# Whole ViT tower (patch embedding, causal 16-head attention, expert-choice MoE) as one hand-synchronised Bass kernel

A Trainium2 kernel in raw Bass, reviewed for correctness before it was run.

## The reference

~~~python
import numpy as np
import jax
import jax.numpy as jnp
def _softmax(x, axis=-1):
    return jax.nn.softmax(x, axis=axis)
def _gelu(x):
    return jax.nn.gelu(x, approximate=True)
def _silu(x):
    return jax.nn.silu(x)
def _sigmoid(x):
    return jax.nn.sigmoid(x)
def _layernorm(x, axis=-1, eps=1e-05):
    m = jnp.mean(x, axis=axis, keepdims=True)
    v = jnp.var(x, axis=axis, keepdims=True)
    return (x - m) / jnp.sqrt(v + eps)
def _scatter_add(tgt, idx, src, axis=0):
    return tgt.at[idx].add(src)
def _segment_sum(src, seg, n):
    return jax.ops.segment_sum(src, seg, n)
kernel_name = 'mk_vit_tower_cls_d1_tok_img1024_r4_31ead9'
def setup_inputs(seed: int=0):
    np.random.seed(seed)
    _w = jnp.asarray
    def _rec_inputs():
        import jax
        import jax.numpy as jnp
        _rk = jax.random.key(seed)
        x = -0.00016672 + 0.999947 * jax.random.normal(jax.random.fold_in(_rk, 1), (16, 3, 96, 96), jnp.float32)
        cls_tok = 0.02 * jax.random.normal(jax.random.fold_in(_rk, 5), (1, 1, 256), jnp.float32)
        return (x, cls_tok)
    x, cls_tok = _rec_inputs()
    def _L0_tok_setup():
        import jax, jax.numpy as jnp
        import numpy as np
        B, C, H, W = (64, 3, 96, 96)
        P = 16
        HP, WP = (H // P, W // P)
        N = HP * WP
        F = C * P * P
        D = 256
        key = jax.random.key(seed)
        k1, k2, k3, k4, k5 = jax.random.split(key, 5)
        data = jax.random.normal(k1, (B, C, H, W), dtype=jnp.float32)
        lim = 1.0 / np.sqrt(F)
        W_lin = jax.random.uniform(k2, (D, F), minval=-lim, maxval=lim, dtype=jnp.float32)
        b_lin = jax.random.uniform(k3, (D,), minval=-lim, maxval=lim, dtype=jnp.float32)
        class_token = jax.random.normal(k4, (1, 1, D), dtype=jnp.float32)
        position_embeddings = jax.random.normal(k5, (1, N + 1, D), dtype=jnp.float32)
        return {'data': data, 'W_lin': W_lin, 'b_lin': b_lin, 'class_token': class_token, 'position_embeddings': position_embeddings}
    _L0_tok_all = _L0_tok_setup()
    _L0_tok_in = {k: v for k, v in _L0_tok_all.items() if k in ('W_lin', 'b_lin', 'class_token', 'position_embeddings')}
    del _L0_tok_all
    def _L0_attn_setup():
        import jax, jax.numpy as jnp
        import numpy as np
        B, T, EMB, HEADS = (4, 512, 256, 16)
        CHUNK = EMB // HEADS
        key = jax.random.key(seed)
        kx, kq, kk, kv, ku = jax.random.split(key, 5)
        s = CHUNK ** (-0.5)
        return {'x': jax.random.normal(kx, (B, T, EMB), jnp.float32), 'Wq': jax.random.normal(kq, (CHUNK, CHUNK), jnp.float32) * s, 'Wk': jax.random.normal(kk, (CHUNK, CHUNK), jnp.float32) * s, 'Wv': jax.random.normal(kv, (CHUNK, CHUNK), jnp.float32) * s, 'Wu': jax.random.normal(ku, (EMB, EMB), jnp.float32) * EMB ** (-0.5), 'bu': jnp.zeros((EMB,), jnp.float32)}
    _L0_attn_all = _L0_attn_setup()
    _L0_attn_in = {k: v for k, v in _L0_attn_all.items() if k in ('Wq', 'Wk', 'Wv', 'Wu', 'bu')}
    del _L0_attn_all
    def _L0_ffn_setup():
        import jax, jax.numpy as jnp
        import numpy as np
        DIM = 256
        NUM_EXPERTS = 8
        HIDDEN = 1024
        CAP_FACTOR = 2.0
        B, S = (4, 512)
        key = jax.random.key(seed)
        ks = jax.random.split(key, 6)
        scale_r = 1.0 / np.sqrt(DIM)
        scale_1 = 1.0 / np.sqrt(DIM)
        scale_2 = 1.0 / np.sqrt(HIDDEN)
        return {'x': jax.random.normal(ks[0], (B, S, DIM), dtype=jnp.float32), 'router_w': jax.random.uniform(ks[1], (NUM_EXPERTS, DIM), jnp.float32, -scale_r, scale_r), 'w1': jax.random.uniform(ks[2], (NUM_EXPERTS, DIM, HIDDEN), jnp.float32, -scale_1, scale_1), 'b1': jax.random.uniform(ks[3], (NUM_EXPERTS, HIDDEN), jnp.float32, -scale_1, scale_1), 'w2': jax.random.uniform(ks[4], (NUM_EXPERTS, HIDDEN, DIM), jnp.float32, -scale_2, scale_2), 'b2': jax.random.uniform(ks[5], (NUM_EXPERTS, DIM), jnp.float32, -scale_2, scale_2)}
    _L0_ffn_all = _L0_ffn_setup()
    _L0_ffn_in = {k: v for k, v in _L0_ffn_all.items() if k in ('router_w', 'w1', 'b1', 'w2', 'b2')}
    del _L0_ffn_all
    return {'x': x, 'cls_tok': cls_tok, 'L0_tok_W_lin': _L0_tok_in['W_lin'], 'L0_tok_b_lin': _L0_tok_in['b_lin'], 'L0_tok_class_token': _L0_tok_in['class_token'], 'L0_tok_position_embeddings': _L0_tok_in['position_embeddings'], 'L0_attn_Wq': _L0_attn_in['Wq'], 'L0_attn_Wk': _L0_attn_in['Wk'], 'L0_attn_Wv': _L0_attn_in['Wv'], 'L0_attn_Wu': _L0_attn_in['Wu'], 'L0_attn_bu': _L0_attn_in['bu'], 'L0_ffn_router_w': _L0_ffn_in['router_w'], 'L0_ffn_w1': _L0_ffn_in['w1'], 'L0_ffn_b1': _L0_ffn_in['b1'], 'L0_ffn_w2': _L0_ffn_in['w2'], 'L0_ffn_b2': _L0_ffn_in['b2']}
def reference(x, cls_tok, L0_tok_W_lin, L0_tok_b_lin, L0_tok_class_token, L0_tok_position_embeddings, L0_attn_Wq, L0_attn_Wk, L0_attn_Wv, L0_attn_Wu, L0_attn_bu, L0_ffn_router_w, L0_ffn_w1, L0_ffn_b1, L0_ffn_w2, L0_ffn_b2):
    import jax
    import jax.numpy as jnp
    def _L0_tok_ref(data, W_lin, b_lin, class_token, position_embeddings):
        import jax, jax.numpy as jnp
        import numpy as np
        B, C, H, W = (64, 3, 96, 96)
        P = 16
        HP, WP = (H // P, W // P)
        N = HP * WP
        F = C * P * P
        D = 256
        b = data.shape[0]
        x = data.reshape(b, C, HP, P, WP, P)
        x = x.transpose(0, 2, 4, 1, 3, 5).reshape(b, N, F)
        x = jnp.einsum('bnf,df->bnd', x, W_lin) + b_lin
        cls = jnp.broadcast_to(class_token, (b, 1, D))
        out = jnp.concatenate([cls, x], axis=1) + position_embeddings
        return out
    def _L0_attn_ref(x, Wq, Wk, Wv, Wu, bu):
        import jax, jax.numpy as jnp
        import numpy as np
        B, T, EMB, HEADS = (4, 512, 256, 16)
        CHUNK = EMB // HEADS
        b, t, d = x.shape
        h = HEADS
        c = d // h
        xh = x.reshape(b, t, h, c)
        scale = d ** (-0.25)
        q = jnp.einsum('bthc,oc->btho', xh, Wq) * scale
        k = jnp.einsum('bthc,oc->btho', xh, Wk) * scale
        v = jnp.einsum('bthc,oc->btho', xh, Wv)
        scores = jnp.einsum('bihc,bjhc->bhij', q, k)
        i = jnp.arange(t)[:, None]
        j = jnp.arange(t)[None, :]
        scores = jnp.where(j > i, -jnp.inf, scores)
        attn = jax.nn.softmax(scores, axis=-1)
        y = jnp.einsum('bhij,bjhc->bihc', attn, v).reshape(b, t, d)
        return y @ Wu.T + bu
    def _L0_ffn_ref(x, router_w, w1, b1, w2, b2):
        import jax, jax.numpy as jnp
        import numpy as np
        DIM = 256
        NUM_EXPERTS = 8
        HIDDEN = 1024
        CAP_FACTOR = 2.0
        B, S = (4, 512)
        Bz, Sz, Dz = x.shape
        E = router_w.shape[0]
        capacity = max(1, int(Sz * CAP_FACTOR / E) + 1)
        scores = jax.nn.softmax(jnp.einsum('bsd,ed->bse', x, router_w), axis=-1)
        scores_t = jnp.swapaxes(scores, 1, 2)
        gate_vals, sel_idx = jax.lax.top_k(scores_t, capacity)
        b_idx = jnp.arange(Bz)[:, None, None]
        tokens = x[b_idx, sel_idx]
        h = jnp.einsum('becd,edh->bech', tokens, w1) + b1[None, :, None, :]
        h = jax.nn.gelu(h, approximate=False)
        y = jnp.einsum('bech,ehd->becd', h, w2) + b2[None, :, None, :]
        gated = y * gate_vals[..., None]
        out = jnp.zeros_like(x).at[b_idx, sel_idx].add(gated)
        return out
    h = _L0_tok_ref(x, L0_tok_W_lin, L0_tok_b_lin, L0_tok_class_token, L0_tok_position_embeddings)
    h = jnp.concatenate([jnp.broadcast_to(cls_tok, (h.shape[0], 1, h.shape[2])), h], axis=1)
    h = h + _L0_attn_ref(_layernorm(h, axis=-1), L0_attn_Wq, L0_attn_Wk, L0_attn_Wv, L0_attn_Wu, L0_attn_bu)
    h = h + _L0_ffn_ref(_layernorm(h, axis=-1), L0_ffn_router_w, L0_ffn_w1, L0_ffn_b1, L0_ffn_w2, L0_ffn_b2)
    return h
_drawn_inputs = setup_inputs
def setup_inputs(seed=0):
    import zlib
    import numpy as np
    out = dict(_drawn_inputs(seed))
    spreads = {'L0_attn_bu': (0.0, 0.1)}
    factors = {'L0_ffn_b1': 8.0, 'L0_ffn_b2': 8.0}
    for name, (base, spread) in spreads.items():
        noise = np.random.default_rng([zlib.crc32(name.encode()), seed]).standard_normal(out[name].shape)
        drawn = base * np.exp(spread * noise) if base else spread * noise
        out[name] = jnp.asarray(drawn.astype(out[name].dtype))
    for name, factor in factors.items():
        out[name] = (out[name] * factor).astype(out[name].dtype)
    return out
~~~

## The kernel

A first version; none has passed the check yet.

The kernel runs the full block for 16 images of 38 tokens on one core, with five engine programs ordered only by explicit semaphores. Tokens are handled in six groups of up to three images, and attention in eight pairs of images with the batch split at partition 64. The causal mask is put in PSUM by a bf16 matmul. V is tripled and masked so that three heads share one product, and a ones column gives the softmax sums. Expert choice is a top-10 search on 128 (image, expert) rows; gather and scatter are matmuls with 0/1 and gated selection matrices, while expert weights stream through four buffers.

~~~python
from contextlib import ExitStack
import concourse.bass as bass
from concourse import mybir
B, C_IN, IMG, PATCH = 16, 3, 96, 16
D, HEADS, HC = 256, 16, 16
NPATCH = (IMG // PATCH) ** 2
S = NPATCH + 2
TOK = B * S
F = C_IN * PATCH * PATCH
KF = F // 128
E, HID = 8, 1024
NH = HID // 128
CAP = max(1, int(S * 2.0 / E) + 1)
SLOTS = B * CAP
GB = 3
GT = GB * S
G = -(-B // GB)
GTP = G * GT
PAIRS = B // 2
UNITS = G // 2
QPAD = TOK + 64 - S
POS = 18
TRIPLES = POS // 3
VC = HC + 1
NBUF = 4
MASKED = -1e30
C_ID, C_KM, C_M3, C_PAT, C_ZM, C_D38, C_LM, C_E8, C_I64 = 0, 128, 132, 148, 178, 181, 219, 237, 245
C_CM = C_I64 + 64
C_END = C_CM + 8 * S
def rows(g):
    return min(GT, TOK - g * GT)
def pics(g):
    return min(GB, B - g * GB)
def tower(nc, xp, wl, rows_a, rows_b, bd, wu, bu, rw, w1, b1, w2, b2, consts, out):
    fp32, bf16 = mybir.dt.float32, mybir.dt.bfloat16
    ALU, ACT, AX = mybir.AluOpType, mybir.ActivationFunctionType, mybir.AxisListType
    with ExitStack() as ctx:
        def sb(name, shape, dt=fp32):
            return ctx.enter_context(nc.sbuf_tensor(name, shape, dt))
        def sem(name):
            return ctx.enter_context(nc.semaphore(name))
        const = sb("const", [128, C_END])
        ident = const[:, C_ID:C_ID + 128]
        constb = sb("constb", [128, C_END - C_E8], bf16)
        e8b = constb[:, 0:8]
        id64b = constb[:, C_I64 - C_E8:C_I64 - C_E8 + 64]
        causalb = constb[:, C_CM - C_E8:C_CM - C_E8 + 8 * S]
        xps = sb("xps", [128, KF * TOK])
        wls = sb("wls", [128, KF, D])
        add_a = sb("add_a", [128, D])
        add_b = sb("add_b", [128, D])
        bds = sb("bds", [128, 3, 128])
        wus = sb("wus", [128, 2, D])
        bus = sb("bus", [128, D])
        rws = sb("rws", [128, 2, E])
        b1s = sb("b1s", [128, E * NH])
        b2s = sb("b2s", [128, E * 2])
        w1s = sb("w1s", [128, NBUF, 2, HID])
        w2s = sb("w2s", [128, NBUF, NH, D])
        h = sb("h", [128, G, D])
        hb = sb("hb", [128, G, D])
        xn = sb("xn", [128, G, D])
        stat = sb("stat", [128, G, 6])
        mv = sb("mv", [128, G, 2])
        ve = sb("ve", [128, G])
        lnv = sb("lnv", [128, G])
        r0 = sb("r0", [128, G])
        nt = sb("nt", [128, G, 2])
        rstd = sb("rstd", [128, G])
        xnT = sb("xnT", [128, 2, GTP])
        qT = sb("qT", [128, 2, QPAD])
        kf = sb("kf", [128, 2, 2, 2 * GT])
        km = sb("km", [128, 2, 4, TOK])
        vb = sb("vb", [128, 2, 2, HEADS, VC])
        mx = sb("mx", [128, 2, HEADS])
        pr = sb("pr", [128, 2, POS, S])
        pT = sb("pT", [128, 2, TRIPLES, 128])
        rs = sb("rs", [128, 2, HEADS])
        ys = sb("ys", [128, 2, HEADS, HC])
        yT = sb("yT", [128, 2, TOK])
        rmax = sb("rmax", [128, G])
        lsh = sb("lsh", [128, G, E])
        lex = sb("lex", [128, G, E])
        rsum = sb("rsum", [128, G])
        rrec = sb("rrec", [128, G])
        sc = sb("sc", [128, G, E])
        zr = sb("zr", [128, G, 128])
        rv = sb("rv", [128, S])
        rv2 = sb("rv2", [128, S])
        top = sb("top", [128, 2, 8])
        isgt = sb("isgt", [128, S])
        ngt = sb("ngt", [128, 1])
        iseq = sb("iseq", [128, S])
        ceq = sb("ceq", [128, S])
        fits = sb("fits", [128, S])
        picked = sb("picked", [128, S])
        cpick = sb("cpick", [128, S])
        slot = sb("slot", [128, S])
        lall = sb("lall", [128, G * GB, S], bf16)
        shared = sb("shared", [128, 2 * B * GT])
        xn3 = shared[:, :].rearrange("p (c b r) -> p c b r", c=2, b=B)
        sel = shared[:, 0:G * E * GB * CAP].rearrange("p (g s) -> p g s", g=G)
        selg = shared[:, G * E * GB * CAP:2 * G * E * GB * CAP].rearrange("p (g s) -> p g s", g=G)
        sgT = sb("sgT", [128, 2, G, GT])
        tokT = sb("tokT", [128, 2, E, SLOTS])
        gT = km[:].rearrange("p c m t -> p (c m t)")[:, 0:2 * NH * SLOTS].rearrange("p (b k s) -> p b k s", b=2, k=NH)
        yeT = xps[:, 0:2 * E * SLOTS].rearrange("p (c q s) -> p c q s", c=2, q=2)
        yq = wls
        ob = hb
        bank = [ctx.enter_context(nc.psum_tensor(f"bank{i}", [128, 512], fp32)) for i in range(8)]
        in_wl, in_const, in_rows, in_bd, in_wu, in_bu, in_rw, in_b = (
            sem(n) for n in ("in_wl", "in_const", "in_rows", "in_bd", "in_wu", "in_bu", "in_rw", "in_b"))
        in_xp = [sem(f"in_xp{g}") for g in range(G)]
        in_w1 = [sem(f"in_w1_{i}") for i in range(NBUF)]
        in_w2 = [sem(f"in_w2_{i}") for i in range(NBUF)]
        (constb_ready, rows_ready, fills_done, hb_done, selg_done, xn3_done) = (
            sem(n) for n in ("constb_ready", "rows_ready", "fills_done", "hb_done", "selg_done", "xn3_done"))
        (patch_done, xnt_ps, q_ps, k_ps, v_ps, s_ps, pt_ps, pv_ps, yt_ps, o_ps, logit_ps, route_ps, slot_ps,
         gather_ps, sgt_ps, f1_ps, f2_ps, yq_ps, sc_ps) = (
            sem(n) for n in ("patch_done", "xnt_ps", "q_ps", "k_ps", "v_ps", "s_ps", "pt_ps", "pv_ps", "yt_ps",
                             "o_ps", "logit_ps", "route_ps", "slot_ps", "gather_ps", "sgt_ps", "f1_ps", "f2_ps",
                             "yq_ps", "sc_ps"))
        (h_done, stats_done, mv_done, ve_done, nt_done, rstd_done, xn_done, km_done, vb_done, mx_done, sub_done,
         rs_done, y_done, soft_done, lsh_done, sc_done, z_done, topk_done, lall_done, sel_done, sgt_done, ye_done,
         ob_done) = (
            sem(n) for n in ("h_done", "stats_done", "mv_done", "ve_done", "nt_done", "rstd_done", "xn_done",
                             "km_done", "vb_done", "mx_done", "sub_done", "rs_done", "y_done", "soft_done",
                             "lsh_done", "sc_done", "z_done", "topk_done", "lall_done", "sel_done", "sgt_done",
                             "ye_done", "ob_done"))
        (ln_done, r0_done, xnt_done, q_done, k_done, exp_done, pt_done, yt_done, lex_done, gather_act,
         gather_dve, gelu_done, yq_act, yq_dve) = (
            sem(n) for n in ("ln_done", "r0_done", "xnt_done", "q_done", "k_done", "exp_done", "pt_done", "yt_done",
                             "lex_done", "gather_act", "gather_dve", "gelu_done", "yq_act", "yq_dve"))
        stored = sem("stored")
        def yq_bank(q, g):
            return 6 if q == 0 else g % 4
        def sc_bank(q, g):
            return 7 if q == 0 else 6 + g % 2
        block = ctx.enter_context(nc.Block())
        @block.sync
        def _(sp):
            sp.dma_start(wls[:], wl).then_inc(in_wl, 16)
            for g in range(G):
                a = KF * GT * g
                sp.dma_start(xps[:, a:a + KF * rows(g)], xp[:, a:a + KF * rows(g)]).then_inc(in_xp[g], 16)
            for e in range(E):
                if e >= NBUF:
                    sp.wait_ge(f1_ps, NH * (e - NBUF + 1))
                sp.dma_start(w1s[:, e % NBUF, :, :], w1[e, :, :, :]).then_inc(in_w1[e % NBUF], 16)
                if e >= NBUF:
                    sp.wait_ge(f2_ps, 2 * (e - NBUF + 1))
                sp.dma_start(w2s[:, e % NBUF, :, :], w2[e, :, :, :]).then_inc(in_w2[e % NBUF], 16)
            for g in range(G):
                sp.wait_ge(ob_done, G + g + 1)
                sp.dma_start(out[g * GT:g * GT + rows(g), :], ob[0:rows(g), g, :]).then_inc(stored, 16)
            sp.wait_ge(stored, 16 * G)
        @block.gpsimd
        def _(pool):
            pool.dma_start(wus[:], wu).then_inc(in_wu, 16)
            pool.dma_start(rws[:], rw).then_inc(in_rw, 16)
            pool.dma_start(b1s[:], b1).then_inc(in_b, 16)
            pool.dma_start(b2s[:], b2).then_inc(in_b, 16)
            pool.wait_ge(in_rows, 32)
            nc.gpsimd.tensor_tensor(add_a[:], add_a[:], add_b[:], ALU.add).then_inc(rows_ready, 1)
            nc.gpsimd.memset(qT[:, :, TOK:QPAD], 0.0).then_inc(fills_done, 1)
            nc.gpsimd.memset(pr[:, :, HEADS:POS, :], 0.0).then_inc(fills_done, 1)
            pool.wait_ge(in_const, 16)
            nc.gpsimd.tensor_copy(constb[:], const[:, C_E8:C_END]).then_inc(constb_ready, 1)
            nc.gpsimd.tensor_copy(
                vb[:, :, :, :, HC], const[:, C_M3:C_M3 + HEADS].unsqueeze(1).unsqueeze(1).to_broadcast([128, 2, 2, HEADS])
            ).then_inc(fills_done, 1)
            nc.gpsimd.memset(zr[:], 0.0).then_inc(fills_done, 1)
            pool.wait_ge(in_bu, 16)
            for g in range(G + 2):
                if g >= 2:
                    k = g - 2
                    pool.wait_ge(xnt_done, k + 1)
                    for c in range(2):
                        last = nc.gpsimd.tensor_copy(
                            xn3[:, c, k * GB:k * GB + pics(k), :].rearrange("p b (r t) -> p b r t", r=3),
                            xnT[:, c, k * GT:k * GT + rows(k)].rearrange("p (b t) -> p b t", t=S).unsqueeze(2)
                            .to_broadcast([128, pics(k), 3, S]))
                    last.then_inc(xn3_done, 1)
                if g == G or g == G + 1:
                    continue
                pool.wait_ge(h_done, g + 1)
                nc.gpsimd.tensor_tensor(hb[0:rows(g), g, :], h[0:rows(g), g, :], bus[0:rows(g), :],
                                        ALU.add).then_inc(hb_done, 1)
            pool.wait_ge(v_ps, PAIRS)
            nc.gpsimd.memset(xnT[:, :, TOK:GTP], 0.0).then_inc(fills_done, 1)
            for g in range(G):
                pool.wait_ge(sel_done, g + 1)
                n = pics(g) * CAP
                nc.gpsimd.tensor_tensor(
                    selg[0:rows(g), g, 0:E * n].rearrange("p (e s) -> p e s", e=E),
                    sel[0:rows(g), g, 0:E * n].rearrange("p (e s) -> p e s", e=E),
                    sc[0:rows(g), g, :].unsqueeze(2).to_broadcast([rows(g), E, n]), ALU.mult).then_inc(selg_done, 1)
        @block.scalar
        def _(act):
            act.dma_start(add_a[:], rows_a).then_inc(in_rows, 16)
            act.dma_start(add_b[:], rows_b).then_inc(in_rows, 16)
            act.dma_start(const[:], consts).then_inc(in_const, 16)
            act.dma_start(bds[:], bd).then_inc(in_bd, 16)
            act.dma_start(bus[:], bu).then_inc(in_bu, 16)
            nc.scalar.preload_act_table_set("natural_log_exp_and_others")
            def first_rstd(g, norm):
                n = rows(g)
                act.wait_ge(ve_done, norm * G + g + 1)
                nc.scalar.activation(lnv[0:n, g:g + 1], ve[0:n, g:g + 1], ACT.Ln).then_inc(ln_done, 1)
                act.wait_ge(ln_done, norm * G + g + 1)
                nc.scalar.activation(r0[0:n, g:g + 1], lnv[0:n, g:g + 1], ACT.Exp, scale=-0.5).then_inc(r0_done, 1)
            def take_xnT(g, norm):
                n = rows(g)
                act.wait_ge(xnt_ps, norm * G + g + 1)
                nc.scalar.activation(xnT[:, :, g * GT:g * GT + n],
                                     bank[2 + g % 2][:, 0:2 * n].rearrange("p (c t) -> p c t", c=2),
                                     ACT.Copy).then_inc(xnt_done, 1)
            def take_qk(u):
                n = min(2 * GT, TOK - 2 * GT * u)
                t0 = 2 * GT * u
                act.wait_ge(q_ps, u + 1)
                nc.scalar.activation(qT[:, :, t0:t0 + n],
                                     bank[4 + 2 * (u % 2)][:, 0:2 * n].rearrange("p (c t) -> p c t", c=2),
                                     ACT.Copy, scale=0.25).then_inc(q_done, 1)
                act.wait_ge(k_ps, u + 1)
                if u >= 2:
                    act.wait_ge(km_done, 4 * (u - 1))
                nc.scalar.activation(kf[:, u % 2, :, 0:n],
                                     bank[5 + 2 * (u % 2)][:, 0:2 * n].rearrange("p (c t) -> p c t", c=2),
                                     ACT.Copy).then_inc(k_done, 1)
            for g in range(G):
                first_rstd(g, 0)
                if g >= 2:
                    take_xnT(g - 2, 0)
                if g == 3:
                    take_qk(0)
                if g == 5:
                    take_qk(1)
            take_xnT(4, 0)
            take_xnT(5, 0)
            take_qk(2)
            def take_pT(p):
                act.wait_ge(pt_ps, p + 1)
                if p >= 2:
                    act.wait_ge(pv_ps, p - 1)
                nc.scalar.activation(pT[0:GT, p % 2, 0:4, :],
                                     bank[4][0:GT, :].rearrange("p (t n) -> p t n", t=4), ACT.Copy).then_inc(pt_done, 1)
                nc.scalar.activation(pT[0:GT, p % 2, 4:6, :],
                                     bank[5][0:GT, 0:256].rearrange("p (t n) -> p t n", t=2),
                                     ACT.Copy).then_inc(pt_done, 1)
            def take_yT(p):
                act.wait_ge(yt_ps, p + 1)
                nc.scalar.activation(
                    yT[:, :, 2 * p * S:2 * (p + 1) * S].rearrange("p c (b t) -> p c b t", b=2),
                    bank[7][:, 0:256].rearrange("p (c b t) -> p c b t", c=2, b=2)[:, :, :, 0:S],
                    ACT.Copy).then_inc(yt_done, 1)
            def weights(p):
                act.wait_ge(sub_done, p + 1)
                nc.scalar.activation(pr[:, p % 2, 0:HEADS, :], pr[:, p % 2, 0:HEADS, :], ACT.Exp).then_inc(exp_done, 1)
            for p in range(PAIRS + 2):
                if p >= 2:
                    take_yT(p - 2)
                if 1 <= p <= PAIRS:
                    take_pT(p - 1)
                if p < PAIRS:
                    weights(p)
            for g in range(G + 2):
                if g < G:
                    first_rstd(g, 1)
                if g >= 2:
                    take_xnT(g - 2, 1)
            act.wait_ge(lsh_done, 2)
            for part, (n, a, b) in enumerate(((GT, 0, G - 1), (rows(G - 1), G - 1, G))):
                nc.scalar.activation(lex[0:n, a:b, :], lsh[0:n, a:b, :], ACT.Exp).then_inc(lex_done, 1)
            for g in range(0, G, 2):
                act.wait_ge(gather_ps, g + 1)
                n = pics(g) * CAP
                nc.scalar.activation(tokT[:, :, :, g * GB * CAP:g * GB * CAP + n],
                                     bank[g % 4][:, 0:2 * E * n].rearrange("p (c e s) -> p c e s", c=2, e=E),
                                     ACT.Copy).then_inc(gather_act, 1)
            def take_yq(q, g):
                i = q * G + g
                act.wait_ge(yq_ps, i + 1)
                if i >= 6:
                    act.wait_ge(sc_ps, i - 5)
                n = 4 * pics(g) * CAP
                nc.scalar.activation(yq[0:n, i % 6, :], bank[yq_bank(q, g)][0:n, 0:D], ACT.Copy).then_inc(yq_act, 1)
            act.wait_ge(in_b, 32)
            for e in range(E):
                if e >= 2:
                    act.wait_ge(f2_ps, 2 * (e - 1))
                for c in range(NH):
                    i = e * NH + c
                    act.wait_ge(f1_ps, i + 1)
                    nc.scalar.activation(gT[:, e % 2, c, :], bank[i % 4][:, 0:SLOTS], ACT.Gelu,
                                         bias=b1s[:, i:i + 1]).then_inc(gelu_done, 1)
            for g in range(0, G, 2):
                take_yq(1, g)
        @block.vector
        def _(dve):
            def norm_stats(g, norm):
                n = rows(g)
                k = norm * G + g + 1
                if norm == 0:
                    dve.wait_ge(patch_done, g + 1)
                    dve.wait_ge(rows_ready, 1)
                    nc.vector.tensor_tensor(h[0:n, g, :], bank[g % 2][0:n, 0:D], add_a[0:n, :], ALU.add).then_inc(h_done, 1)
                else:
                    dve.wait_ge(o_ps, g + 1)
                    dve.wait_ge(hb_done, g + 1)
                    nc.vector.tensor_tensor(h[0:n, g, :], bank[g % 2][0:n, 0:D], hb[0:n, g, :], ALU.add).then_inc(h_done, 1)
                dve.wait_ge(h_done, k)
                nc.vector.bn_stats(stat[0:n, g, :], h[0:n, g, :]).then_inc(stats_done, 1)
                dve.wait_ge(stats_done, k)
                nc.vector.bn_aggr(mv[0:n, g, :], stat[0:n, g, :]).then_inc(mv_done, 1)
                dve.wait_ge(mv_done, k)
                nc.vector.tensor_scalar(ve[0:n, g:g + 1], mv[0:n, g, 1:2], 1e-5, None, ALU.add).then_inc(ve_done, 1)
            def norm_apply(g, norm):
                n = rows(g)
                k = norm * G + g + 1
                dve.wait_ge(r0_done, k)
                nc.vector.scalar_tensor_tensor(nt[0:n, g, 0:1], r0[0:n, g:g + 1], ve[0:n, g:g + 1], r0[0:n, g:g + 1],
                                               ALU.mult, ALU.mult).then_inc(nt_done, 1)
                dve.wait_ge(nt_done, 2 * k - 1)
                nc.vector.tensor_scalar(nt[0:n, g, 1:2], nt[0:n, g, 0:1], -0.5, 1.5, ALU.mult, ALU.add).then_inc(nt_done, 1)
                dve.wait_ge(nt_done, 2 * k)
                nc.vector.tensor_tensor(rstd[0:n, g:g + 1], r0[0:n, g:g + 1], nt[0:n, g, 1:2], ALU.mult).then_inc(rstd_done, 1)
                dve.wait_ge(rstd_done, k)
                if norm == 1:
                    dve.wait_ge(xnt_ps, G)
                dst, src = xn[0:n, g, :], h[0:n, g, :]
                if norm == 0:
                    dst = dst.rearrange("p (c f r) -> p c f r", c=2, f=2)
                    src = src.rearrange("p (f c r) -> p c f r", c=2, f=2)
                nc.vector.tensor_scalar(dst, src, mv[0:n, g, 0:1], rstd[0:n, g:g + 1],
                                        ALU.subtract, ALU.mult).then_inc(xn_done, 1)
            def spread_k(u):
                n = min(2 * GT, TOK - 2 * GT * u)
                t0 = 2 * GT * u
                dve.wait_ge(k_done, u + 1)
                for m in range(4):
                    nc.vector.tensor_scalar(km[:, :, m, t0:t0 + n], kf[:, u % 2, :, 0:n],
                                            const[:, C_KM + m:C_KM + m + 1], None, ALU.mult).then_inc(km_done, 1)
            norm_stats(0, 0)
            for g in range(1, G):
                norm_stats(g, 0)
                norm_apply(g - 1, 0)
                if g == 4:
                    spread_k(0)
            norm_apply(G - 1, 0)
            spread_k(1)
            spread_k(2)
            def take_v(p):
                dve.wait_ge(v_ps, p + 1)
                if p >= 2:
                    dve.wait_ge(pv_ps, p - 1)
                if p == 0:
                    dve.wait_ge(in_const, 16)
                nc.vector.tensor_tensor(
                    vb[0:GT, p % 2, :, :, 0:HC], bank[6][0:GT, :].rearrange("p (b h c) -> p b h c", b=2, h=HEADS),
                    const[0:GT, C_M3:C_M3 + HEADS].unsqueeze(1).unsqueeze(3).to_broadcast([GT, 2, HEADS, HC]),
                    ALU.mult).then_inc(vb_done, 1)
            def subtract_max(p):
                s = 2 * (p % 2)
                dve.wait_ge(s_ps, p + 1)
                for f in range(2):
                    nc.vector.tensor_reduce(mx[:, p % 2, 8 * f:8 * f + 8],
                                            bank[s + f][:, 0:8 * S].rearrange("p (h t) -> p h t", h=8), AX.X,
                                            ALU.max).then_inc(mx_done, 1)
                if p >= 2:
                    dve.wait_ge(pt_ps, p - 1)
                for f in range(2):
                    dve.wait_ge(mx_done, 2 * p + f + 1)
                    last = nc.vector.tensor_tensor(
                        pr[:, p % 2, 8 * f:8 * f + 8, :], bank[s + f][:, 0:8 * S].rearrange("p (h t) -> p h t", h=8),
                        mx[:, p % 2, 8 * f:8 * f + 8].unsqueeze(2).to_broadcast([128, 8, S]), ALU.subtract)
                last.then_inc(sub_done, 1)
            def divide(p):
                y = bank[7][:, 0:HEADS * VC].rearrange("p (h c) -> p h c", h=HEADS)
                dve.wait_ge(pv_ps, p + 1)
                nc.vector.reciprocal(rs[:, p % 2, :], y[:, :, HC]).then_inc(rs_done, 1)
                dve.wait_ge(rs_done, p + 1)
                if p >= 2:
                    dve.wait_ge(yt_ps, p - 1)
                nc.vector.tensor_tensor(ys[:, p % 2, :, :], y[:, :, 0:HC],
                                        rs[:, p % 2, :].unsqueeze(2).to_broadcast([128, HEADS, HC]),
                                        ALU.mult).then_inc(y_done, 1)
            for p in range(PAIRS + 1):
                if p < PAIRS:
                    take_v(p)
                    subtract_max(p)
                if p >= 1:
                    divide(p - 1)
            norm_stats(0, 1)
            for g in range(1, G):
                norm_stats(g, 1)
                norm_apply(g - 1, 1)
            norm_apply(G - 1, 1)
            parts = ((GT, 0, G - 1), (rows(G - 1), G - 1, G))
            logits = bank[4][:, 0:G * E].rearrange("p (g e) -> p g e", e=E)
            dve.wait_ge(logit_ps, G)
            for n, a, b in parts:
                nc.vector.tensor_reduce(rmax[0:n, a:b], logits[0:n, a:b, :], AX.X, ALU.max).then_inc(soft_done, 1)
            for k, (n, a, b) in enumerate(parts):
                dve.wait_ge(soft_done, k + 1)
                nc.vector.tensor_tensor(lsh[0:n, a:b, :], logits[0:n, a:b, :],
                                        rmax[0:n, a:b].unsqueeze(2).to_broadcast([n, b - a, E]),
                                        ALU.subtract).then_inc(lsh_done, 1)
            for k, (n, a, b) in enumerate(parts):
                dve.wait_ge(lex_done, k + 1)
                nc.vector.tensor_reduce(rsum[0:n, a:b], lex[0:n, a:b, :], AX.X, ALU.add).then_inc(soft_done, 1)
            for k, (n, a, b) in enumerate(parts):
                dve.wait_ge(soft_done, 3 + k)
                nc.vector.reciprocal(rrec[0:n, a:b], rsum[0:n, a:b]).then_inc(soft_done, 1)
            for k, (n, a, b) in enumerate(parts):
                dve.wait_ge(soft_done, 5 + k)
                nc.vector.tensor_tensor(sc[0:n, a:b, :], lex[0:n, a:b, :],
                                        rrec[0:n, a:b].unsqueeze(2).to_broadcast([n, b - a, E]),
                                        ALU.mult).then_inc(sc_done, 1)
            dve.wait_ge(fills_done, 4)
            for k, (n, a, b) in enumerate(parts):
                dve.wait_ge(sc_done, k + 1)
                for g in range(a, b):
                    m = pics(g)
                    last = nc.vector.tensor_tensor(
                        zr[0:n, g, g * GB * E:g * GB * E + m * E].rearrange("p (b e) -> p b e", b=m),
                        sc[0:n, g, :].unsqueeze(1).to_broadcast([n, m, E]),
                        const[0:n, C_ZM:C_ZM + m].unsqueeze(2).to_broadcast([n, m, E]), ALU.mult)
            last.then_inc(z_done, 1)
            steps = [0]
            def step(ins):
                ins.then_inc(topk_done, 1)
                steps[0] += 1
                dve.wait_ge(topk_done, steps[0])
            dve.wait_ge(route_ps, 1)
            step(nc.vector.tensor_copy(rv[:], bank[5][:, 0:S]))
            step(nc.vector.max(top[:, 0, :], rv[:]))
            step(nc.vector.match_replace(rv2[:], top[:, 0, :], rv[:], -1.0))
            step(nc.vector.max(top[:, 1, :], rv2[:]))
            least = top[:, 1, CAP - 9:CAP - 8]
            step(nc.vector.tensor_scalar(isgt[:], rv[:], least, 0.0, ALU.is_gt, ALU.add, accum_out=ngt[:]))
            step(nc.vector.tensor_scalar(iseq[:], rv[:], least, None, ALU.is_equal))
            step(nc.vector.tensor_tensor_scan(ceq[:], iseq[:], iseq[:], 0.0, ALU.add, ALU.bypass))
            step(nc.vector.tensor_scalar(fits[:], ceq[:], ngt[:], float(CAP), ALU.add, ALU.is_le))
            step(nc.vector.tensor_tensor(fits[:], fits[:], iseq[:], ALU.mult))
            step(nc.vector.tensor_tensor(picked[:], fits[:], isgt[:], ALU.add))
            step(nc.vector.tensor_tensor_scan(cpick[:], picked[:], picked[:], 0.0, ALU.add, ALU.bypass))
            step(nc.vector.tensor_tensor(slot[:], cpick[:], picked[:], ALU.mult))
            nc.vector.tensor_tensor(lall[:], slot[:].unsqueeze(1).to_broadcast([128, G * GB, S]),
                                    const[:, C_LM:C_LM + G * GB].unsqueeze(2).to_broadcast([128, G * GB, S]),
                                    ALU.mult).then_inc(lall_done, 1)
            dve.wait_ge(slot_ps, 1)
            slots = bank[6][:, 0:G * E].rearrange("p (g e) -> p g e", e=E)
            for g in range(G):
                n, m = rows(g), pics(g) * CAP
                nc.vector.tensor_tensor(sel[0:n, g, 0:E * m].rearrange("p (e s) -> p e s", e=E), slots[0:n, g, :].unsqueeze(2).to_broadcast([n, E, m]),
                                        const[0:n, C_PAT:C_PAT + m].unsqueeze(1).to_broadcast([n, E, m]),
                                        ALU.is_equal).then_inc(sel_done, 1)
            for g in range(1, G, 2):
                dve.wait_ge(gather_ps, g + 1)
                n = pics(g) * CAP
                nc.vector.tensor_copy(tokT[:, :, :, g * GB * CAP:g * GB * CAP + n],
                                      bank[g % 4][:, 0:2 * E * n].rearrange("p (c e s) -> p c e s", c=2, e=E)
                                      ).then_inc(gather_dve, 1)
            for r in range(3):
                dve.wait_ge(sgt_ps, r + 1)
                for k in range(4):
                    q, g = divmod(4 * r + k, G)
                    n, m = rows(g), 4 * pics(g) * CAP
                    last = nc.vector.tensor_copy(sgT[0:m, q, g, 0:n], bank[6 + r % 2][0:m, k * GT:k * GT + n])
                last.then_inc(sgt_done, 1)
            def take_ye(e):
                for c in range(2):
                    dve.wait_ge(f2_ps, 2 * e + c + 1)
                    bias = b2s[:, 2 * e + c:2 * e + c + 1]
                    full, m, w = (G - 1) * GB * CAP, GB * CAP, pics(G - 1) * CAP
                    nc.vector.tensor_scalar(
                        yeT[:, c, e // 4, 0:4 * full].rearrange("p (g e s) -> p g e s", g=G - 1, e=4)[:, :, e % 4, :],
                        bank[4 + c][:, 0:full].rearrange("p (g s) -> p g s", s=m), bias, None, ALU.add)
                    nc.vector.tensor_scalar(yeT[:, c, e // 4, 4 * full + e % 4 * w:4 * full + (e % 4 + 1) * w],
                                            bank[4 + c][:, full:SLOTS], bias, None, ALU.add).then_inc(ye_done, 1)
            def take_yq(q, g):
                i = q * G + g
                dve.wait_ge(yq_ps, i + 1)
                if i >= 6:
                    dve.wait_ge(sc_ps, i - 5)
                n = 4 * pics(g) * CAP
                nc.vector.tensor_copy(yq[0:n, i % 6, :], bank[yq_bank(q, g)][0:n, 0:D]).then_inc(yq_dve, 1)
            def add_out(q, g):
                n = rows(g)
                dve.wait_ge(sc_ps, q * G + g + 1)
                if q == 1:
                    dve.wait_ge(ob_done, g + 1)
                nc.vector.tensor_tensor(ob[0:n, g, :], bank[sc_bank(q, g)][0:n, 0:D],
                                        (h if q == 0 else ob)[0:n, g, :], ALU.add).then_inc(ob_done, 1)
            dve.wait_ge(in_b, 32)
            for e in range(E):
                if e == 4:
                    for g in range(G):
                        take_yq(0, g)
                        add_out(0, g)
                take_ye(e)
            for g in range(1, G, 2):
                take_yq(1, g)
            for g in range(G):
                add_out(1, g)
        @block.tensor
        def _(pe):
            def mm(out_, lhsT, rhs, start=True, stop=True, **kw):
                return nc.tensor.matmul(out_, lhsT, rhs, start=start, stop=stop, **kw)
            def transpose_rows(g, norm):
                n = rows(g)
                pe.wait_ge(xn_done, norm * G + g + 1)
                if norm == 0 and g == 0:
                    pe.wait_ge(in_const, 16)
                if g >= 2:
                    pe.wait_ge(xnt_done, norm * G + g - 1)
                for c in range(2):
                    last = mm(bank[2 + g % 2][:, c * n:c * n + n], xn[0:n, g, c * 128:c * 128 + 128],
                              ident[0:n, 0:n], is_transpose=True)
                last.then_inc(xnt_ps, 1)
            def project_qk(u):
                n = min(2 * GT, TOK - 2 * GT * u)
                t0 = 2 * GT * u
                pe.wait_ge(xnt_done, 2 * u + 2)
                if u == 0:
                    pe.wait_ge(in_bd, 16)
                if u >= 2:
                    pe.wait_ge(q_done, u - 1)
                    pe.wait_ge(k_done, u - 1)
                for which, done in ((0, q_ps), (1, k_ps)):
                    for c in range(2):
                        last = mm(bank[4 + 2 * (u % 2) + which][:, c * n:c * n + n], bds[:, which, :],
                                  xnT[:, c, t0:t0 + n])
                    last.then_inc(done, 1)
            pe.wait_ge(in_wl, 16)
            for g in range(G):
                n = rows(g)
                pe.wait_ge(in_xp[g], 16)
                if g >= 2:
                    pe.wait_ge(h_done, g - 1)
                x = xps[:, KF * GT * g:KF * GT * g + KF * n].rearrange("p (k t) -> p k t", k=KF)
                for k in range(KF):
                    last = mm(bank[g % 2][0:n, 0:D], x[:, k, :], wls[:, k, :], k == 0, k == KF - 1)
                last.then_inc(patch_done, 1)
                if g >= 2:
                    transpose_rows(g - 2, 0)
                if g == 3:
                    project_qk(0)
                if g == 5:
                    project_qk(1)
            transpose_rows(4, 0)
            transpose_rows(5, 0)
            project_qk(2)
            def values(p):
                pe.wait_ge(xn3_done, min(G, (2 * p + 1) // GB + 1))
                if p == 0:
                    pe.wait_ge(q_done, 2)
                else:
                    pe.wait_ge(vb_done, p)
                for b in range(2):
                    dst = bank[6][0:GT, b * D:b * D + D].rearrange("p (f c r) -> p c f r", f=2, c=2)
                    for c in range(2):
                        last = mm(dst[:, :, c, :], xn3[:, c, 2 * p + b, :], bds[:, 2, :])
                last.then_inc(v_ps, 1)
            def scores(p):
                s = 2 * (p % 2)
                if p == 0:
                    pe.wait_ge(constb_ready, 1)
                    pe.wait_ge(fills_done, 1)
                    pe.wait_ge(h_done, G)
                    pe.wait_ge(q_done, UNITS)
                    pe.wait_ge(km_done, 4 * UNITS)
                if p >= 2:
                    pe.wait_ge(sub_done, p - 1)
                for f in range(2):
                    for b in range(2):
                        mm(bank[s + f][64 * b:64 * b + 64, 0:8 * S], id64b[64 * f:64 * f + S, :],
                           causalb[64 * f:64 * f + S, :], True, False, skip_group_check=True)
                for c in range(2):
                    for f in range(2):
                        for b in range(2):
                            t = (2 * p + b) * S
                            last = mm(bank[s + f][64 * b:64 * b + 64, 4 * S * c:4 * S * (c + 1)],
                                      qT[64 * f:64 * f + 64, c, t:t + 64], km[64 * f:64 * f + 64, c, :, t:t + S],
                                      False, c == 1, skip_group_check=True)
                last.then_inc(s_ps, 1)
            def transpose_weights(p):
                pe.wait_ge(exp_done, p + 1)
                if p == 0:
                    pe.wait_ge(fills_done, 2)
                    pe.wait_ge(k_done, UNITS)
                else:
                    pe.wait_ge(pt_done, 2 * p)
                for t in range(TRIPLES):
                    last = mm(bank[4 + t // 4][0:GT, 128 * (t % 4):128 * (t % 4) + 128],
                              pr[:, p % 2, 3 * t:3 * t + 3, :], ident, is_transpose=True)
                last.then_inc(pt_ps, 1)
            def weigh_values(p):
                pe.wait_ge(pt_done, 2 * p + 2)
                pe.wait_ge(vb_done, p + 1)
                if p == 0:
                    pe.wait_ge(fills_done, 3)
                else:
                    pe.wait_ge(yt_done, p)
                for t in range(TRIPLES):
                    m = min(3, HEADS - 3 * t)
                    for b in range(2):
                        last = mm(bank[7][64 * b:64 * b + 64, 3 * t * VC:(3 * t + m) * VC],
                                  pT[0:GT, p % 2, t, 64 * b:64 * b + 64], vb[0:GT, p % 2, b, 3 * t:3 * t + m, :])
                last.then_inc(pv_ps, 1)
            def transpose_y(p):
                pe.wait_ge(y_done, p + 1)
                for c in range(2):
                    last = mm(bank[7][:, c * 128:c * 128 + 128], ys[:, p % 2, 8 * c:8 * c + 8, :], ident,
                              is_transpose=True)
                last.then_inc(yt_ps, 1)
            for p in range(PAIRS + 2):
                if p < PAIRS:
                    values(p)
                    scores(p)
                if p >= 2:
                    transpose_y(p - 2)
                if 1 <= p <= PAIRS:
                    transpose_weights(p - 1)
                    weigh_values(p - 1)
            def attention_out(g):
                n = rows(g)
                if g == 0:
                    pe.wait_ge(in_wu, 16)
                    pe.wait_ge(sub_done, PAIRS)
                pe.wait_ge(yt_done, min(PAIRS, (GB * (g + 1) + 1) // 2))
                if g >= 2:
                    pe.wait_ge(h_done, G + g - 1)
                for c in range(2):
                    last = mm(bank[g % 2][0:n, 0:D], yT[:, c, g * GT:g * GT + n], wus[:, c, :], c == 0, c == 1)
                last.then_inc(o_ps, 1)
            def route(g):
                pe.wait_ge(xnt_done, G + g + 1)
                if g == 0:
                    pe.wait_ge(in_rw, 16)
                if g == G - 1:
                    pe.wait_ge(fills_done, 5)
                for c in range(2):
                    last = mm(bank[4][0:GT, g * E:g * E + E], xnT[:, c, g * GT:g * GT + GT], rws[:, c, :], c == 0, c == 1)
                last.then_inc(logit_ps, 1)
            for g in range(G + 3):
                if g < G:
                    attention_out(g)
                if 2 <= g < G + 2:
                    transpose_rows(g - 2, 1)
                if g >= 3:
                    route(g - 3)
            pe.wait_ge(z_done, 1)
            for g in range(G):
                n = rows(g)
                last = mm(bank[5][:, 0:S], zr[0:n, g, :], const[0:n, C_D38:C_D38 + S], g == 0, g == G - 1)
            last.then_inc(route_ps, 1)
            pe.wait_ge(lall_done, 1)
            for g in range(G):
                last = mm(bank[6][0:GT, g * E:g * E + E], lall[:, GB * g:GB * g + GB, :], e8b)
            last.then_inc(slot_ps, 1)
            pe.wait_ge(h_done, 2 * G)
            for g in range(G):
                n, m = rows(g), pics(g) * CAP
                pe.wait_ge(sel_done, g + 1)
                if g >= 4:
                    pe.wait_ge(gather_act if g % 2 == 0 else gather_dve, (g - 4) // 2 + 1)
                for c in range(2):
                    last = mm(bank[g % 4][:, c * E * m:c * E * m + E * m], xn[0:n, g, c * 128:c * 128 + 128],
                              sel[0:n, g, 0:E * m])
                last.then_inc(gather_ps, 1)
            def layer1(e):
                pe.wait_ge(in_w1[e % NBUF], 16 * (e // NBUF + 1))
                if e == 0:
                    pe.wait_ge(gather_act, G // 2)
                    pe.wait_ge(gather_dve, G // 2)
                for c in range(NH):
                    i = e * NH + c
                    if i >= 4:
                        pe.wait_ge(gelu_done, i - 3)
                    for k in range(2):
                        last = mm(bank[i % 4][:, 0:SLOTS], w1s[:, e % NBUF, k, c * 128:c * 128 + 128], tokT[:, k, e, :],
                                  k == 0, k == 1)
                    last.then_inc(f1_ps, 1)
            def layer2(e):
                pe.wait_ge(in_w2[e % NBUF], 16 * (e // NBUF + 1))
                pe.wait_ge(gelu_done, NH * (e + 1))
                for c in range(2):
                    if e >= 1:
                        pe.wait_ge(ye_done, 2 * e - 1 + c)
                    for k in range(NH):
                        last = mm(bank[4 + c][:, 0:SLOTS], w2s[:, e % NBUF, k, c * 128:c * 128 + 128],
                                  gT[:, e % 2, k, :], k == 0, k == NH - 1)
                    last.then_inc(f2_ps, 1)
            def transpose_gates(r):
                if r >= 2:
                    pe.wait_ge(sgt_done, r - 1)
                for k in range(4):
                    q, g = divmod(4 * r + k, G)
                    n, m = rows(g), pics(g) * CAP
                    pe.wait_ge(selg_done, g + 1)
                    last = mm(bank[6 + r % 2][0:4 * m, k * GT:k * GT + n], selg[0:n, g, 4 * q * m:4 * (q + 1) * m],
                              ident[0:n, 0:n], is_transpose=True)
                last.then_inc(sgt_ps, 1)
            def transpose_ye(q, g):
                m = pics(g) * CAP
                if q == 0 and g >= 1:
                    pe.wait_ge(yq_dve, g)
                if q == 1 and g < 4:
                    pe.wait_ge(gelu_done, NH * E)
                if q == 1 and g >= 4:
                    pe.wait_ge(yq_act if g % 2 == 0 else yq_dve, (g - 4) // 2 + 1 + (0 if g % 2 == 0 else G))
                for c in range(2):
                    last = mm(bank[yq_bank(q, g)][0:4 * m, c * 128:c * 128 + 128],
                              yeT[:, c, q, 4 * g * GB * CAP:4 * g * GB * CAP + 4 * m], ident, is_transpose=True)
                last.then_inc(yq_ps, 1)
            def scatter(q, g):
                n, m = rows(g), 4 * pics(g) * CAP
                if q == 0:
                    pe.wait_ge(yq_dve, g + 1)
                    if g >= 1:
                        pe.wait_ge(ob_done, g)
                else:
                    pe.wait_ge(yq_act if g % 2 == 0 else yq_dve, g // 2 + 1 + (0 if g % 2 == 0 else G))
                    pe.wait_ge(ob_done, G + max(0, g - 1))
                mm(bank[sc_bank(q, g)][0:n, 0:D], sgT[0:m, q, g, 0:n], yq[0:m, (q * G + g) % 6, :]).then_inc(sc_ps, 1)
            layer1(0)
            for r in range(3):
                transpose_gates(r)
            for e in range(E):
                if e + 1 < E:
                    layer1(e + 1)
                if e == 4:
                    pe.wait_ge(sgt_done, 3)
                    pe.wait_ge(ye_done, 8)
                    for g in range(G):
                        transpose_ye(0, g)
                        scatter(0, g)
                layer2(e)
            pe.wait_ge(ye_done, 2 * E)
            for g in range(G):
                transpose_ye(1, g)
            for g in range(G):
                scatter(1, g)
def shape_constants():
    import numpy as np
    c = np.zeros((128, C_END), np.float32)
    p = np.arange(128)
    c[:, C_ID:C_ID + 128] = np.eye(128)
    for m in range(4):
        c[:, C_KM + m] = 0.25 * ((p % 64) // HC == m)
    for i in range(HEADS):
        c[:, C_M3 + i] = p // S == i % 3
    for b in range(GB):
        for s in range(CAP):
            c[:, C_PAT + b * CAP + s] = np.where(p // S == b, s + 1, -1)
        c[:, C_ZM + b] = p // S == b
    for s in range(S):
        c[:, C_D38 + s] = p % S == s
    for b in range(G * GB):
        c[:, C_LM + b] = p // E == b
    for e in range(E):
        c[:, C_E8 + e] = p % E == e
    for r in (0, 64):
        for i in range(S):
            c[r + i, C_I64 + i] = 1
    for r in (0, 64):
        for i in range(S):
            for hd in range(8):
                c[r + i, C_CM + hd * S + i + 1:C_CM + hd * S + S] = MASKED
    return c
def kernel(x, cls_tok, L0_tok_W_lin, L0_tok_b_lin, L0_tok_class_token, L0_tok_position_embeddings, L0_attn_Wq,
           L0_attn_Wk, L0_attn_Wv, L0_attn_Wu, L0_attn_bu, L0_ffn_router_w, L0_ffn_w1, L0_ffn_b1, L0_ffn_w2,
           L0_ffn_b2):
    import numpy as np
    import concourse.bacc as bacc
    from concourse.bass_utils import run_bass_kernel_spmd
    a = lambda v: np.ascontiguousarray(np.asarray(v))
    side = IMG // PATCH
    xf = a(x).reshape(B, C_IN, side, PATCH, side, PATCH).transpose(1, 3, 5, 0, 2, 4).reshape(F, B, NPATCH)
    xt = np.zeros((F, B, S), np.float32)
    xt[:, :, 2:] = xf
    xt = xt.reshape(KF, 128, TOK)
    xp = np.concatenate([xt[:, :, g * GT:g * GT + rows(g)].transpose(1, 0, 2).reshape(128, -1) for g in range(G)], axis=1)
    wl = a(L0_tok_W_lin).T.reshape(KF, 128, D).transpose(1, 0, 2)
    one_a = np.concatenate([a(cls_tok).reshape(1, D), a(L0_tok_position_embeddings).reshape(S - 1, D)])
    one_b = np.concatenate([np.zeros((1, D), np.float32), a(L0_tok_class_token).reshape(1, D),
                            np.repeat(a(L0_tok_b_lin).reshape(1, D), NPATCH, axis=0)])
    rows_a, rows_b = (np.resize(v, (128, D)) for v in (one_a, one_b))
    bd = np.zeros((128, 3, 128), np.float32)
    for w, m in enumerate((L0_attn_Wq, L0_attn_Wk, L0_attn_Wv)):
        for i in range(128 // HC):
            bd[i * HC:(i + 1) * HC, w, i * HC:(i + 1) * HC] = a(m).T
    wu = a(L0_attn_Wu).T.reshape(2, 128, D).transpose(1, 0, 2)
    bu = np.repeat(a(L0_attn_bu).reshape(1, D), 128, axis=0)
    rw = a(L0_ffn_router_w).T.reshape(2, 128, E).transpose(1, 0, 2)
    w1 = a(L0_ffn_w1).reshape(E, 2, 128, HID).transpose(0, 2, 1, 3)
    b1 = a(L0_ffn_b1).reshape(E * NH, 128).T
    w2 = a(L0_ffn_w2).reshape(E, NH, 128, D).transpose(0, 2, 1, 3)
    b2 = a(L0_ffn_b2).reshape(E * 2, 128).T
    arrays = dict(xp=xp, wl=wl, rows_a=rows_a, rows_b=rows_b, bd=bd, wu=wu, bu=bu, rw=rw, w1=w1, b1=b1, w2=w2, b2=b2,
                  consts=shape_constants())
    arrays = {f"{n}_dram": np.ascontiguousarray(v) for n, v in arrays.items()}
    nc = bacc.Bacc("TRN2", target_bir_lowering=False, num_devices=1)
    args = [nc.dram_tensor(n, v.shape, mybir.dt.float32, kind="ExternalInput").ap() for n, v in arrays.items()]
    out = nc.dram_tensor("out_dram", (TOK, D), mybir.dt.float32, kind="ExternalOutput").ap()
    tower(nc, *args, out)
    r = run_bass_kernel_spmd(nc, [arrays], core_ids=[0])
    return r.results[0]["out_dram"].reshape(B, S, D)
~~~

## The check

The check is the build for the chip, then a run in the instruction-level simulator with its race detector on. The run must end, and the outputs must be finite and agree with the reference within bounds. The ways it can end:

A. it passes
B. a data race: two accesses to the same memory (SBUF, PSUM or DRAM) that nothing orders, a PSUM bank conflict among them
C. a semaphore race: a wait that different increments can meet, or an increment or clear that is not ordered with a wait and can change what the wait sees
D. deadlock or hang: instructions wait on each other for ever, whether the build finds the cycle, the simulator stops, or the run times out
E. NaN or inf turns up in an output or on the way
F. wrong values: finite, but they differ from the reference by more than the check allows
G. a read of memory that was never written or still holds another tile's data, or an access out of bounds
H. the build refuses the kernel: no space, an operand or instruction that the hardware rules do not allow, or a check of the builder such as low-precision accumulation
I. the chip stops the program with an error

## The review, before the run

**Space.** The SBUF tensors sum to 208,896 bytes per partition. The Trainium skill's SBUF page gives about 208 KiB usable (212,992), so they fit. The eight `bank` tensors fill PSUM exactly. About 85 semaphores are used.

**Aliases.**
- `sel`/`selg` over `xn3` need 2880 of 3648 elements. Pool waits `v_ps, PAIRS` before writing `selg`. DVE has waited all eight `v_ps` before `sel`.
- `gT` in `km` needs 2560 of 4864, long after the last `scores`.
- `yeT` in `xps` and `yq` in `wls` start after all patch matmuls. `ob` in `hb` has its last reader on DVE.

**PSUM banks.**
- Banks 0/1: patch is held by `h_done`, scores by `sub_done, p - 1`, attention output by `sub_done, PAIRS`, gather by `h_done, 2 * G`.
- Banks 2/3: scores(1) follows `xnt_done` 6 through `project_qk(2)`. Gather follows `xnt_done` 12 through `route(5)`.
- Banks 4/5: q/k, then `pT` (`pt_done, 2 * p`), logits, `rv`, then layer 2 (`ye_done, 2 * e - 1 + c`).
- Bank 6: `vb_done, p`. The gate transposes overwrite the slots only after the gather loop has waited `sel_done` 6.
- Bank 7: PV, `y_done`, transpose, `yt_done`, next PV, all strictly ordered.
- In the last phase ACT reads banks 0 and 2 while DVE reads 1 and 3.

**Mask group.** Each (f, b) pair owns bank `s + f` and quadrants 2b and 2b+1. The one `start=True` therefore clears only its own written-bits, and both c halves then add. Row tile f always writes bank `s + f`, so two row tiles never share a bank. Rows 38–63 take a zero mask and finite q; the last slice ends at 570+64 = 634 = `QPAD`, which is zero-filled.

**Counts.**
- `gather_act` and `gather_dve` reach 3 each.
- `yq_dve` is 6 for q=0, then 7 to 9, matching the `+ G` offsets. `yq_act` is 1 to 3.
- `ob_done` reaches 12, and SP waits `G + g + 1`.
- `fills_done` has five Pool increments in order, and each waiter names the right one.
- A reused `in_w1`/`in_w2` semaphore is incremented again only after `f1_ps`/`f2_ps` show the earlier wait passed.

**Deadlock.**
- `spread_k(0)` on DVE at g=4 needs `take_qk(0)` on ACT at g=3, which needs only patches 0–3.
- Gelu of expert e+1 needs `f2_ps` 2e, from `layer2(e-1)`, which PE issues before `layer1(e+1)`.
- The q=0 scatter at e=4 appears at the same point of the PE and DVE programs.

**Same-engine reads.** The DVE chains wait on their own semaphores (`mv_done`, `nt_done`, `mx_done`, `rs_done`, `soft_done`, `step`).

**Interleaved writers.** ACT and DVE write alternate `tokT` columns unordered, and the `qT` and `xnT` pads are filled beside ACT writes. These are element-disjoint, so only a detector using bounding boxes would object. The `vb` ones column is ordered before `take_v` through `xn3_done`.

**Layout.** `xn` column c·128+f·64+r holds channel f·128+c·64+r, so scores land at head 8f+4c+m. The V output view restores natural order. `selg`, `yeT` and `sgT` agree on (expert, image, slot), including the 40-row last group.

**Uninitialised reads.** `pr` heads 16–17, `zr`, the `xnT` tail and the `qT` tail are all filled and waited for. `vb` is read only on partitions 0–113.

**Numerics.** The rsqrt has a Newton step. The mask is finite (-1e30), and row sums are at least 1. Rank 10 is `top[:, 1, 1:2]`, with ties taken in index order. Only a near-tie around 1e-6 could swap a token.

**Least trusted.** The top-k block: `tensor_tensor_scan(..., ALU.add, ALU.bypass)` must act as a running sum, and `accum_out` must sum. After it come builder checks on multi-dimensional matmul operands such as `dst[:, :, c, :]` against a flat 128-column `rhs`.

Chances: A 0.63, B 0.08, C 0.02, D 0.03, E 0.02, F 0.08, G 0.03, H 0.10, I 0.01.

Forecast: A.

## The result

The version gave wrong values.

~~~text
output 0 (16, 38, 256): relative error 2.386e-01 (under 2e-2 is asked for); farthest at (10, 0, 202): -0.24358300864696503 for 1.6960116624832153
~~~

## The repair

A later version passed the same check. Against the failing version:

~~~diff
--- before.py
+++ after.py
@@ -561,7 +561,7 @@
                 for b in range(2):
                     dst = bank[6][0:GT, b * D:b * D + D].rearrange("p (f c r) -> p c f r", f=2, c=2)
                     for c in range(2):
-                        last = mm(dst[:, :, c, :], xn3[:, c, 2 * p + b, :], bds[:, 2, :])
+                        last = mm(dst[:, c, :, :], xn3[:, c, 2 * p + b, :], bds[:, 2, :])
                 last.then_inc(v_ps, 1)
             def scores(p):
                 s = 2 * (p % 2)
~~~

## Why

**The fault.** It is the output slice of the V product in `values`:

`last = mm(dst[:, :, c, :], xn3[:, c, 2 * p + b, :], bds[:, 2, :])`

`norm_apply` for the first norm permutes the channels. It writes `xn` through `"p (c f r) -> p c f r"` and reads `h` through `"p (f c r) -> p c f r"`. So chunk c of `xnT`, at partition f·64+r, holds channel f·128+c·64+r, with r running over 64.

The matrix in `bds[:, 2, :]` is block-diagonal in blocks of 16. Output column f·64+r of the product for chunk c is therefore V in the slot of that same channel. Its natural place within that image's 256 columns of `bank[6]` is f·128+c·64+r.

The view `dst` splits the 256 columns as (f c r) and hands them out with the c axis ahead of the f axis. `dst[:, :, c, :]` therefore pins the f axis to the loop's `c` and lets the c axis run. Chunk c lands at columns c·128+f·64+r, one contiguous run of 128.

Case by case:
- c = f = 0: channels 0–63 land at 0–63, heads 0–3 right.
- c = 0, f = 1: channels 128–191 land at 64–127, so heads 8–11 sit where heads 4–7 belong.
- c = 1, f = 0: channels 64–127 land at 128–191, so heads 4–7 sit where heads 8–11 belong.
- c = f = 1: channels 192–255 land at 192–255, heads 12–15 right.

The stages it has to agree with use natural order. `scores` puts head 8f+4c+m at index 8f+4c+m of `pr`. `take_v` reads `bank[6]` as `"p (b h c) -> p b h c"`. `attention_out` multiplies by `wus` in natural channel order. Heads 4–7 thus weigh the values of heads 8–11, and the reverse.

**How the message follows.** Both splits have length 2, so the wrong slice has the same shape. All 256 columns are still written, each once, in the same bank and by the same instructions. Nothing is unordered, unwritten or non-finite. `Wu` spreads the 128 wrong channels held in `yT` over all output channels, and the result passes into the second norm, the router and the experts. The run ends with "relative error 2.386e-01 (under 2e-2 is asked for)".

The farthest element is token 0 of image 10. Under the causal mask token 0 attends only to itself with weight 1, so its attention row is simply its V row with the two blocks exchanged.

**The repair.** It changes that one line to `dst[:, c, :, :]`. This pins the c axis, so chunk c goes to f·128+c·64+r: two runs of 64 columns, 128 apart. It cures the fault, since values reach their own heads and the same check passes. The diff touches nothing else, so the top-k block, the selection matrices, the semaphores and the aliases were not at fault.

**Not settled.** No run compares intermediate tensors. How much of the error comes straight from attention, and how much from tokens routed differently afterwards, is not shown. The figure 2.386e-01 cannot be derived by hand from what is printed.

## On a chip

It would do the same harm on a chip: the matmul would write V to the columns its access pattern names, and the result would be finite and wrong without an error. This rests on the code's indexing alone; no chip run is shown.

## The review in hindsight

The review worked out the permutation correctly and stopped one step short: "`xn` column c·128+f·64+r holds channel f·128+c·64+r, so scores land at head 8f+4c+m. The V output view restores natural order." The second sentence was asserted, not computed. The index is named `c`, which makes the slice look like a choice on the c axis; the review shows no count of which axis of the rearranged view that index sits on.

It even quoted the very expression, but only as a possible builder complaint: "multi-dimensional matmul operands such as `dst[:, :, c, :]` against a flat 128-column `rhs`".

One substitution would have shown the fault. With c = 1, `dst[:, :, c, :]` covers columns 128–255. The first 64 output columns of that product are channels 64–127, so they land 64 columns too far. The parallel line in `norm_apply` uses the same order of axes and could have served as the comparison.

The place given least trust, the top-k block, is untouched by the repair and passed with it. The forecast was A with 0.63, and F had 0.08.

## What to carry to other kernels

When a kernel permutes channels on purpose, follow one off-diagonal index (here c = 1, f = 0) with numbers through every producer and consumer. Here the diagonal cases come out right either way.

After a `rearrange`, count the axes of the result and match each position of the slice to a name; the name of a loop variable proves nothing. Where two axes have equal length, shapes agree under either indexing, and in this run the result was an error in values only.
